# A change to a kernel

A Trainium2 kernel in raw Bass. Each change is traced through the code before it is run; then its result is given, and at the end why.

## The inputs

From the reference program:

~~~python
kernel_name = 'mk_adaln_attn_ffn_d1_seqx_r4_553b1d'
~~~

The reference program's inputs, by name, type and shape:

~~~text
x: float32 [8, 512, 256]
cond_1024: float32 [8, 256]
L0_cond_Wx: float32 [256, 256]
L0_cond_Wh: float32 [256, 256]
L0_cond_b: float32 [256]
L0_attn_A_log: float32 [64]
L0_attn_D: float32 [256]
L0_attn_C_re: float32 [256, 64]
L0_attn_C_im: float32 [256, 64]
L0_attn_log_dt: float32 [256]
L0_cond2_W_f: float32 [256, 256]
L0_cond2_b_f: float32 [256]
L0_cond2_W_i: float32 [256, 256]
L0_cond2_b_i: float32 [256]
L0_cond2_W_h: float32 [256, 256]
L0_cond2_b_h: float32 [256]
L0_ffn_router_w: float32 [256, 16]
L0_ffn_router_b: float32 [16]
L0_ffn_w_gate: float32 [16, 256, 352]
L0_ffn_w_up: float32 [16, 256, 352]
L0_ffn_w_down: float32 [16, 352, 256]
L0_ffn_sw_gate: float32 [256, 352]
L0_ffn_sw_up: float32 [256, 352]
L0_ffn_sw_down: float32 [352, 256]
~~~

## The kernel

This version passes the check below. Parts that the changes do not touch are left out, as marked.

~~~python
from contextlib import ExitStack
import concourse.bass as bass
from concourse import mybir
F32 = mybir.dt.float32
I32 = mybir.dt.int32
BF16 = mybir.dt.bfloat16
ACT = mybir.ActivationFunctionType
ALU = mybir.AluOpType
AX = mybir.AxisListType
P = 128
B, S, D = 8, 512, 256
C = D // P
TB = S // P
R = B * TB
Q = 32
J = P // Q
W = D // J
FILL = 256
G = 8
NST = 64
NH = NST // Q
NG = D // J
CG = 4
NCH = NG // CG
F = 352
FT = [(0, 128), (128, 128), (256, 96)]
NE, K = 16, 2
CAP = int(-(-1.25 * B * S * K // NE))
CT = CAP // P
HALF = CAP // 2
N = B * S
PIECES = 8
EPS = 1e-8
WARM = 16
TURNS = [[(0, t, 6, t) for t in range(4)], [(1, t, 7, t) for t in range(4)], [(c, 4, 6, c) for c in range(2)]]
EARLY = 2
def build(nc, x_tok, x_steps, h0_rec, h0_gate, wx_d, wh_d, b_rec_d, a_bc_d, a_q_d, dt_bc_d, dt_q_d, c_q_d, d_k_d,
          gate_w, gate_b, router_w, router_b, sh_gate, sh_up, sh_down, ex_gate, ex_up, ex_down,
          ident_d, consts_d, iota_t_d, tri_d, resets_d, iota_e_d, out, stage):
    k_pad = nc.dram_tensor("k_pad", [D, 2 * P], F32).ap()
    slots_in = nc.dram_tensor("slots_in", [NE * CAP, D], F32).ap()
    slots_out = nc.dram_tensor("slots_out", [NE * CAP, D], F32).ap()
    with ExitStack() as ctx:
        def sb(name, shape, dt=F32):
            return ctx.enter_context(nc.sbuf_tensor(name, shape, dt))
        def sem(name):
            return ctx.enter_context(nc.semaphore(name))
        xtok = sb("xtok", [P, R, D])
        big = sb("big", [P, R * D])
        uT = big[:, :].rearrange("p (k t b) -> p k t b", k=C, b=B)
        hidT = big[:, :].rearrange("p (c r t) -> p c r t", c=C, t=P)
        tok = sb("tok", [P, R * D])
        u_tok = tok[:, :].rearrange("p (g j r) -> p g j r", j=J, r=R)
        hid_tok = tok[:, :].rearrange("p (r d) -> p r d", d=D)
        mid = sb("mid", [P, R * D])
        x1T = mid[:, :].rearrange("p (c r t) -> p c r t", c=C, t=P)
        arena = sb("arena", [P, 11776])
        wx = sb("wx", [P, C, D])
        wh = sb("wh", [P, C, D])
        brow = sb("brow", [1, D])
        h0r = sb("h0r", [P, C, B])
        h0g = sb("h0g", [P, C, B])
        a_bc = sb("a_bc", [P, NST])
        a_q = sb("a_q", [P, NH])
        dt_bc = sb("dt_bc", [P, NG, J])
        dt_q = sb("dt_q", [P, NG])
# ... lines 67 to 75 left out
        consts = sb("consts", [P, 8])
        iota_t = sb("iota_t", [P, P])
        tri = sb("tri", [P, 2, P])
        resets = sb("resets", [P, NE, R])
        iota_e = sb("iota_e", [P, 2, NE])
        zero = sb("zero", [P, CT * D])
        xst = sb("xst", [P, 2, C, G, B])
        zt = sb("zt", [P, 2, W])
        hring = sb("hring", [P, 2 * G, C, B])
        def part(at, shape):
            n = 1
            for s in shape:
                n *= s
            v = arena[:, at:at + n]
            if len(shape) == 2:
                return v.rearrange("p (a b) -> p a b", a=shape[0])
            if len(shape) == 3:
                return v.rearrange("p (a b c) -> p a b c", a=shape[0], b=shape[1])
            if len(shape) == 4:
                return v.rearrange("p (a b c d) -> p a b c d", a=shape[0], b=shape[1], c=shape[2])
            return v
# ... lines 97 to 109 left out
        wt = part(7808, [2, R])
        lgT = part(8000, [2, 512])
        swg = part(9100, [C, F])
        swu = part(9804, [C, F])
        swd = part(10508, [3, D])
        sact3 = mid[:, 6400:7936].rearrange("p (f t) -> p f t", f=3)
        sup = mid[:, 3840:4864].rearrange("p (z t) -> p z t", z=2)
        ssil = part(8000, [2, 512])
        xg = mid[:, 0:2560].rearrange("p (z t d) -> p z t d", z=2, t=CT)
        xgT = mid[:, 2560:3840].rearrange("p (c t) -> p c t", c=C)
        eact = mid[:, 3840:5760].rearrange("p (f t) -> p f t", f=3)
        esil = mid[:, 5760:6400].rearrange("p (z t) -> p z t", z=2)
        yo = arena[:, 0:2560].rearrange("p (z t d) -> p z t d", z=2, t=CT)
        ewg = arena[:, 2560:3968].rearrange("p (z c f) -> p z c f", z=2, c=C)
        ewu = arena[:, 3968:5376].rearrange("p (z c f) -> p z c f", z=2, c=C)
        ewd = arena[:, 5376:6912].rearrange("p (z f d) -> p z f d", z=2, f=3)
        NGB = 8
        gath = mid[:, 0:NGB * D].rearrange("p (z d) -> p z d", z=NGB)
        ps = ctx.enter_context(nc.psum_tensor("ps", [P, 8, 512], F32))
        names = """s_const s_x s_ps0 s_zero s_dtm s_dta s_lam s_kq s_kqe s_kc s_kmm s_kev s_sum s_zt s_h s_xdone s_hist
            s_utr s_uev s_ust s_pa s_pe s_qa s_qe s_tmm s_st s_xc s_qmm s_y s_ytr s_x1 s_c s_out
            s_x1tr s_x1ev s_gmm s_fic s_r s_ap s_ip s_new s_q s_w s_cs s_hid s_htr s_hev s_hadd s_lg s_lge s_ltr s_z s_e s_cnt s_rank s_idx
            s_sw s_smm s_ssil s_sact s_sdn s_sacc s_sc s_zf
            s_xtr s_xev s_emm s_esil s_eact s_edn s_eev s_comb""".split()
        sems = {n: sem(n) for n in names}
        (s_const, s_x, s_ps0, s_zero, s_dtm, s_dta, s_lam, s_kq, s_kqe, s_kc, s_kmm, s_kev, s_sum, s_zt, s_h, s_xdone, s_hist,
         s_utr, s_uev, s_ust, s_pa, s_pe, s_qa, s_qe, s_tmm, s_st, s_xc, s_qmm, s_y, s_ytr, s_x1, s_c, s_out,
         s_x1tr, s_x1ev, s_gmm, s_fic, s_r, s_ap, s_ip, s_new, s_q, s_w, s_cs, s_hid, s_htr, s_hev, s_hadd, s_lg, s_lge, s_ltr, s_z, s_e, s_cnt, s_rank, s_idx,
         s_sw, s_smm, s_ssil, s_sact, s_sdn, s_sacc, s_sc, s_zf,
         s_xtr, s_xev, s_emm, s_esil, s_eact, s_edn, s_eev, s_comb) = [sems[n] for n in names]
        s_xs = [sem("s_xs0"), sem("s_xs1")]
        s_kst = sem("s_kst")
        s_late = sem("s_late")
        s_t0 = [sem("s_t00"), sem("s_t01")]
        s_yst = [sem("s_yst0"), sem("s_yst1")]
        s_ew = [sem("s_ew0"), sem("s_ew1")]
        s_xg = [sem("s_xg0"), sem("s_xg1")]
        s_g = [sem(f"s_g{i}") for i in range(NGB)]
        block = ctx.enter_context(nc.Block())
# ... lines 149 to 152 left out
        LOADED, LATE = 16 * len(loads), 16 * len(late)
        @block.sync
        def _(sp):
            for z in range(2):
                sp.dma_start(xst[:, z], x_steps[z]).then_inc(s_xs[z], 16)
            for dst, src in loads:
                sp.dma_start(dst[:], src).then_inc(s_const, 16)
            sp.wait_ge(s_zero, 1)
            sp.dma_start(k_pad[:, 0:P].rearrange("(c p) t -> p c t", p=P), zero[:, 0:C * P].rearrange("p (c t) -> p c t", c=C)).then_inc(s_kst, 16)
            sp.wait_ge(s_kst, 16)
            kv = k_pad[:, P:2 * P].rearrange("(c q j) t -> j c q t", c=J, j=CG)
            def ahead(i, z):
                sp.wait_ge(s_xdone, 2 * i + z + 1)
                sp.dma_start(xst[:, z], x_steps[bass.ds(2 * i + 2 + z, 1)].rearrange("o p k t b -> (o p) k t b")).then_inc(s_xs[z], 16)
            with sp.Fori(0, NCH) as i:
                for z in range(2):
                    ahead(i, z)
                sp.wait_ge(s_kev, i + 1)
                for j in range(CG):
                    sp.dma_start(kv[j, :, bass.ds(i, 1)].rearrange("c q t -> (c q) t"), ksb[Q * j:Q * j + J]).then_inc(s_kst, 16)
            with sp.Fori(NCH, NCH + PIECES) as i:
                for z in range(2):
                    ahead(i, z)
                sp.dma_start(xtok[:, bass.ds(i * (R // PIECES) - NCH * (R // PIECES), R // PIECES)], x_tok[:, bass.ds(i * (R // PIECES) - NCH * (R // PIECES), R // PIECES)]).then_inc(s_x, 16)
            with sp.Fori(NCH + PIECES, S // G // 2 - 1) as i:
                for z in range(2):
# ... lines 179 to 183 left out
            def toeplitz(z, chunk):
                for g in range(CG):
                    sp.dma_start(tp[:, z, g, :, 0:P], kt[:, :, bass.ds(chunk * CG + g, 1), :].rearrange("p j o t -> p j (o t)")).then_inc(s_t0[z], 16)
            for z in range(2):
                toeplitz(z, z)
            for e in range(NE):
                sp.dma_start(slots_in[e * CAP:(e + 1) * CAP].rearrange("(p t) d -> p (t d)", p=P), zero[:]).then_inc(s_zf, 16)
            with sp.Fori(1, NCH // 2) as i:
                for z in range(2):
# ... lines 193 to 199 left out
            if stage == 2:
                sp.wait_ge(s_hid, 2 * B)
                sp.dma_start(out.rearrange("p r d -> p (r d)"), big[:]).then_inc(s_out, 16)
                sp.wait_ge(s_out, 16)
                return
            sp.wait_ge(s_x1, NCH)
            sp.dma_start(swg, sh_gate).then_inc(s_sw, 16)
            sp.dma_start(swu, sh_up).then_inc(s_sw, 16)
            sp.dma_start(swd, sh_down).then_inc(s_sw, 16)
            def weights(z, e):
                sp.dma_start(ewg[:, z], ex_gate[bass.ds(e, 1)].rearrange("o p c f -> (o p) c f")).then_inc(s_ew[z], 16)
                sp.dma_start(ewu[:, z], ex_up[bass.ds(e, 1)].rearrange("o p c f -> (o p) c f")).then_inc(s_ew[z], 16)
                sp.dma_start(ewd[:, z], ex_down[bass.ds(e, 1)].rearrange("o p c f -> (o p) c f")).then_inc(s_ew[z], 16)
            def inputs(z, e):
                sp.dma_start(xg[:, z], slots_in[bass.ds(e * CAP, CAP)].rearrange("(t p) d -> p t d", p=P)).then_inc(s_xg[z], 16)
            sp.wait_ge(s_idx, 1)
            for z in range(2):
                weights(z, z)
            sp.wait_ge(s_sc, 16 * R * K)
            for z in range(2):
                inputs(z, z)
            def results(z, e):
                sp.dma_start(slots_out[bass.ds(e * CAP, CAP)].rearrange("(t p) d -> p t d", p=P), yo[:, z]).then_inc(s_yst[z], 16)
            with sp.Fori(0, NE // 2 - 1) as i:
                for z in range(2):
                    sp.wait_ge(s_xtr, 6 * i + 3 * z + 3)
                    inputs(z, 2 * i + z + 2)
                    sp.wait_ge(s_edn, 10 * i + 5 * z + 5)
                    weights(z, 2 * i + z + 2)
                    sp.wait_ge(s_eev, 10 * i + 5 * z + 5)
                    results(z, 2 * i + z)
            for z in range(2):
                sp.wait_ge(s_eev, 5 * (NE - 2 + z) + 5)
                results(z, NE - 2 + z)
            for r in range(R):
                sp.wait_ge(s_comb, 2 * r + 2)
                sp.dma_start(out[:, r], xtok[:, r]).then_inc(s_out, 16)
            sp.wait_ge(s_out, 16 * R)
        @block.gpsimd
        def _(pool):
            pool.memset(zero[:], 0.0).then_inc(s_zero, 1)
            def decay_args(z, chunk, done):
                d = dta_q[:, bass.ds(CG * chunk, CG), :].rearrange("p g h -> p (g h)")
                pool.tensor_tensor(qx[:, z], d.unsqueeze(2).to_broadcast([P, CG * NH, P]), iota_t[:].unsqueeze(1).to_broadcast([P, CG * NH, P]), ALU.mult).then_inc(done, 1)
            def power_args(z, chunk):
                pool.tensor_tensor(tp[:, z, :, :, P:P + NST].rearrange("p g j n -> p (g j) n"), dt_bc[:, bass.ds(CG * chunk, CG), :].rearrange("p g j -> p (g j)").unsqueeze(2).to_broadcast([P, CG * J, NST]),
                                   a_bc[:].unsqueeze(1).to_broadcast([P, CG * J, NST]), ALU.mult).then_inc(s_pa, 1)
            pool.wait_ge(s_const, LOADED)
            pool.wait_ge(s_dta, 1)
            decay_args(0, 0, s_kq)
            with pool.Fori(1, NCH) as i:
                pool.wait_ge(s_zero, 1)
                pool.wait_ge(s_kmm, i)
                decay_args(0, i, s_kq)
# ... lines 254 to 259 left out
            def conv_args(s, z):
                pool.wait_ge(s_zero, 1)
                pool.wait_ge(s_tmm, s + 1)
                power_args(z, s + 2)
                pool.wait_ge(s_zero, 1)
                pool.wait_ge(s_qmm, 2 * s + 2)
                decay_args(z, s + 2, s_qa)
# ... lines 267 to 269 left out
            if stage == 1:
                return
            def gate_products(n, b, z, first):
                v = lambda m: gbuf[:, z, m]
                pool.wait_ge(s_zero, 1)
                pool.wait_ge(s_r, n + 1)
                pool.tensor_tensor(v(4), v(0), v(2), ALU.mult).then_inc(s_ap, 1)
                pool.tensor_tensor(v(5), v(1), v(2), ALU.mult).then_inc(s_ip, 1)
                if not first:
                    hidden_sum(n - 1, b - (1 - z), 1 - z)
                pool.wait_ge(s_zero, 1)
                pool.wait_ge(s_ip, n + 1)
                pool.wait_ge(s_fic, 3 * n + 3)
                pool.tensor_tensor(v(5), v(5), v(3), ALU.mult).then_inc(s_new, 1)
                pool.wait_ge(s_zero, 1)
                pool.wait_ge(s_q, n + 1)
                pool.wait_ge(s_new, n + 1)
                pool.tensor_tensor(v(5), v(5), v(7), ALU.mult).then_inc(s_w, 1)
            def hidden_sum(n, b, z):
                pool.wait_ge(s_zero, 1)
                pool.wait_ge(s_cs, n + 1)
                pool.tensor_tensor(hidT[:, z, bass.ds(TB * b, TB), :].rearrange("p r t -> p (r t)"), gbuf[:, z, 7], gbuf[:, z, 6], ALU.add).then_inc(s_hid, 1)
            for z in range(2):
                gate_products(z, 0, z, z == 0)
# ... lines 294 to 299 left out
            for n in range(2 * B):
                b, c = n // 2, n % 2
                pool.wait_ge(s_hev, n + 1)
                pool.tensor_tensor(xtok[:, 4 * b:4 * b + 4, c * P:(c + 1) * P], xtok[:, 4 * b:4 * b + 4, c * P:(c + 1) * P],
                                   hid_tok[:, 4 * b:4 * b + 4, c * P:(c + 1) * P], ALU.add).then_inc(s_hadd, 1)
            for b in range(EARLY):
                for f, (f0, fw) in enumerate(FT):
                    nf = 3 * b + f
                    pool.wait_ge(s_ssil, nf + 1)
                    if b >= 1:
                        pool.wait_ge(s_sdn, b)
                    pool.tensor_tensor(sact3[0:fw, f], ssil[0:fw, nf % 2], sup[0:fw, nf % 2], ALU.mult).then_inc(s_sact, 1)
            pool.wait_ge(s_zf, 16 * NE)
            pool.wait_ge(s_idx, 1)
            for r in range(R):
                for k in range(K):
                    pool.indirect_dma_start(out=slots_in[:, :], out_offset=bass.IndirectOffsetOnAxis(ap=idx[:, k, r:r + 1], axis=0),
                                            in_=hid_tok[:, r, :], in_offset=None, bounds_check=NE * CAP - 1, oob_is_err=False).then_inc(s_sc, 16)
            for z in range(2):
                pool.wait_ge(s_yst[z], 8 * NE)
            for n in range(K * R):
                r, k = n // 2, n % 2
                if n >= NGB:
                    pool.wait_ge(s_comb, n - NGB + 1)
                pool.indirect_dma_start(out=gath[:, n % NGB], out_offset=None, in_=slots_out[:, :],
                                        in_offset=bass.IndirectOffsetOnAxis(ap=idx[:, 2 + k, r:r + 1], axis=0)).then_inc(s_g[n % NGB], 16)
        @block.tensor
        def _(pe):
            pe.wait_ge(s_ps0, 1)
            pe.wait_ge(s_zero, 1)
            zero16 = zero[:].bitcast(BF16)
            def keep_up(columns):
                nc.tensor.matmul(ps[:, 6, 0:columns], zero16[:, 0:P], zero16[:, 0:columns], start=True, stop=True)
            def kernel_sums():
                for h in range(NH):
                    for j in range(CG):
                        last = nc.tensor.matmul(ps[Q * j:Q * j + J, 2, 0:P], cblk[:, j, h], qx[:, 0, NH * j + h], start=h == 0, stop=h == NH - 1, tile_position=(0, Q * j))
                last.then_inc(s_kmm, 1)
            def xpart(bank, t):
                for k in range(C):
                    for j in range(J):
                        nc.tensor.matmul(ps[Q * j:Q * j + B, bank, t * W:(t + 1) * W], xst[:, bank, k, t], wx[:, k, j * W:(j + 1) * W],
                                         start=t == 0 and k == 0, stop=False, skip_group_check=True, tile_position=(0, Q * j))
                for j in range(J):
                    last = nc.tensor.matmul(ps[Q * j:Q * j + B, bank, t * W:(t + 1) * W], tri[0:1, 1, 0:B], brow[:, j * W:(j + 1) * W],
                                            start=False, stop=False, skip_group_check=True, tile_position=(0, Q * j))
                return last
# ... lines 347 to 352 left out
            last.then_inc(s_xdone, 1)
            def steps(i, bank, more, kernel):
                for t in range(G):
                    n = bank * G + t
# ... lines 357 to 374 left out
            IT = S // G // 2
# ... lines 376 to 423 left out
            def by_time(s, z, wait):
                pe.wait_ge(s_y, 2 * s + 2)
                if wait:
                    pe.wait_ge(s_x1, s - 1)
                for g in range(CG):
                    last = nc.tensor.transpose(ps[:, 4 + z, g * P:(g + 1) * P], ysb[:, z, g], ident[:])
                last.then_inc(s_ytr, 1)
                for _ in range(2):
                    keep_up(512)
# ... lines 433 to 450 left out
            def x1_turned(b):
                for c in range(C):
                    if b >= 3:
                        pe.wait_ge(s_hev, 2 * (b - 3) + c + 1)
                    elif b >= 1:
                        pe.wait_ge(s_x1ev, 2 * (b - 1) + c + 1)
                    for tb in range(TB):
                        last = nc.tensor.transpose(ps[:, 6 + c, tb * P:(tb + 1) * P], xtok[:, 4 * b + tb, c * P:(c + 1) * P], ident[:])
                    last.then_inc(s_x1tr, 1)
            def hid_turned(b):
                pe.wait_ge(s_hid, 2 * b + 2)
                for c in range(C):
                    pe.wait_ge(s_x1ev, min(2 * (b + 2) + c + 1, 2 * B))
                    if b >= B - 2:
                        pe.wait_ge(s_hev, 2 * (b - 1) + c + 1)
                    for tb in range(TB):
                        last = nc.tensor.transpose(ps[:, 6 + c, tb * P:(tb + 1) * P], hidT[:, c, 4 * b + tb, :], ident[:])
                    last.then_inc(s_htr, 1)
# ... lines 469 to 500 left out
            for b in range(B):
                for f, (f0, fw) in enumerate(FT):
                    if nf >= 2:
                        pe.wait_ge(s_sact, nf - 1)
                    for h, w in enumerate((swg, swu)):
                        for c in range(C):
                            last = nc.tensor.matmul(ps[0:fw, 2 * h + nf % 2, :], w[:, c, f0:f0 + fw], hidT[:, c, 4 * b:4 * b + 4, :].rearrange("p r t -> p (r t)"), start=c == 0, stop=c == C - 1)
                    last.then_inc(s_smm, 1)
                    nf += 1
                pe.wait_ge(s_sact, nf)
# ... lines 511 to 516 left out
                if b == 0:
# ... lines 518 to 520 left out
                    last.then_inc(s_rank, 1)
            def inputs_turned(i, z, units):
                pe.wait_ge(s_xg[z], 16 * i + 16)
                for u in units:
                    if u == 2:
                        pe.wait_ge(s_xev, 6 * i + 3 * z + 1)
                    for c, t, bank, at in TURNS[u]:
                        last = nc.tensor.transpose(ps[:, bank, at * P:(at + 1) * P], xg[:, z, t, c * P:(c + 1) * P], ident[:])
                    last.then_inc(s_xtr, 1)
            def expert(i, z, first, more):
                pe.wait_ge(s_xev, 6 * i + 3 * z + 3)
                pe.wait_ge(s_ew[z], 48 * i + 48)
                for m in range(6):
                    hf, f = m // 3, m % 3
                    f0, fw = FT[f]
                    if not (first and m < 2):
                        pe.wait_ge(s_eact, 12 * i + 6 * z + m - 1)
                    for h, w in enumerate((ewg, ewu)):
                        for c in range(C):
                            last = nc.tensor.matmul(ps[0:fw, 2 * h + m % 2, 0:HALF], w[:, z, c, f0:f0 + fw], xgT[:, c, hf * HALF:(hf + 1) * HALF], start=c == 0, stop=c == C - 1)
                    last.then_inc(s_emm, 1)
                if more:
                    inputs_turned(i + z, 1 - z, (0, 1))
                for t in range(CT):
                    pe.wait_ge(s_eact, 12 * i + 6 * z + (3 if (t + 1) * P <= HALF else 6))
                    if not (first and t < 2):
                        pe.wait_ge(s_eev, 10 * i + 5 * z + t - 1)
                    for f, (f0, fw) in enumerate(FT):
                        last = nc.tensor.matmul(ps[:, 4 + (z + t) % 2, 0:D], eact[0:fw, f, t * P:(t + 1) * P], ewd[0:fw, z, f], start=f == 0, stop=f == 2)
                    last.then_inc(s_edn, 1)
                    if more and t == 0:
                        inputs_turned(i + z, 1 - z, (2,))
            inputs_turned(0, 0, (0, 1, 2))
            for z in range(2):
                expert(0, z, z == 0, True)
            with pe.Fori(1, NE // 2 - 1) as i:
                for z in range(2):
                    expert(i, z, False, True)
# ... lines 559 to 561 left out
        def _(act):
# ... lines 563 to 570 left out
            def steps(i, kernel):
                for n in range(2 * G):
                    act.wait_ge(s_zt, 2 * G * i + n + 1)
                    nc.scalar.activation(hring[:, n], zt[:, n % 2].rearrange("p (k q) -> p k q", k=C)[:, :, 0:B], ACT.Tanh).then_inc(s_h, 1)
                    if kernel and 2 <= n < 2 + CG * NH:
                        if n == 2:
                            act.wait_ge(s_kq, i + 1)
                        last = nc.scalar.activation(qx[:, 0, n - 2], qx[:, 0, n - 2], ACT.Exp, scale=-1.0)
                        if n == 1 + CG * NH:
                            last.then_inc(s_kqe, 1)
# ... lines 581 to 584 left out
            def powers(s, z):
                act.wait_ge(s_pa, s + 1)
                nc.scalar.activation(tp[:, z, :, :, P:P + NST], tp[:, z, :, :, P:P + NST], ACT.Exp, scale=consts[:, 4:5]).then_inc(s_pe, 1)
            def decays(s, z):
                act.wait_ge(s_qa, s + 1)
                nc.scalar.activation(qx[:, z], qx[:, z], ACT.Exp, scale=-1.0).then_inc(s_qe, 1)
            def sums_out(s, z, wait):
                if wait:
                    act.wait_ge(s_ytr, s - 1)
                for hb in range(2):
                    act.wait_ge(s_qmm, 2 * s + hb + 1)
                    nc.scalar.activation(ysb[:, z, 2 * hb:2 * hb + 2], ps[:, 2 * z + hb, 0:2 * (P + NST)].rearrange("p (g t) -> p g t", g=2)[:, :, 0:P], ACT.Copy).then_inc(s_y, 1)
# ... lines 597 to 613 left out
            def x1_out(b):
                for c in range(C):
                    act.wait_ge(s_zero, 1)
                    act.wait_ge(s_x1tr, 2 * b + c + 1)
                    nc.scalar.activation(x1T[:, c, bass.ds(TB * b, TB), :], ps[:, 6 + c, :].rearrange("p (r t) -> p r t", r=TB), ACT.Copy).then_inc(s_x1ev, 1)
            def gates(n, z, wait):
                act.wait_ge(s_gmm, n + 1)
                if wait:
                    act.wait_ge(s_new, n - 1)
                for q, function in enumerate((ACT.Sigmoid, ACT.Sigmoid, ACT.Identity)):
                    nc.scalar.activation(gbuf[:, z, q if q < 2 else 3], ps[:, 3 * z + q, :], function, bias=gb[:, q, z:z + 1]).then_inc(s_fic, 1)
            def hid_out(b):
                for c in range(C):
                    act.wait_ge(s_zero, 1)
                    act.wait_ge(s_htr, 2 * b + c + 1)
                    nc.scalar.activation(hid_tok[:, bass.ds(TB * b, TB), c * P:(c + 1) * P], ps[:, 6 + c, :].rearrange("p (r d) -> p r d", r=TB), ACT.Copy).then_inc(s_hev, 1)
            x1_out(0)
            x1_out(1)
# ... lines 632 to 645 left out
            act.wait_ge(s_hid, 2 * B)
            nc.scalar.activation(lgT, ps[:, 0:2, :], ACT.Copy).then_inc(s_lge, 1)
            act.wait_ge(s_z, 1)
            nc.scalar.activation(rt[:, 1], rt[:, 1], ACT.Exp).then_inc(s_e, 1)
            act.preload_act_table(ACT.Silu)
            for nf in range(3 * B):
                fw = FT[nf % 3][1]
                act.wait_ge(s_smm, nf + 1)
                if nf >= 2:
                    act.wait_ge(s_sact, nf - 1)
                silu = nc.scalar.activation(ssil[0:fw, nf % 2], ps[0:fw, nf % 2, :], ACT.Silu)
                if nf < 3 * EARLY:
                    silu = nc.scalar.activation(sup[0:fw, nf % 2], ps[0:fw, 2 + nf % 2, :], ACT.Copy)
                silu.then_inc(s_ssil, 1)
            def expert(i, z, first):
                for m in range(6):
                    fw = FT[m % 3][1]
                    act.wait_ge(s_emm, 12 * i + 6 * z + m + 1)
                    if not (first and m < 2):
                        act.wait_ge(s_eact, 12 * i + 6 * z + m - 1)
                    nc.scalar.activation(esil[0:fw, m % 2], ps[0:fw, m % 2, 0:HALF], ACT.Silu).then_inc(s_esil, 1)
                for t in range(CT):
                    act.wait_ge(s_edn, 10 * i + 5 * z + t + 1)
                    if t == 0 and not first_two(i, z, first):
                        act.wait_ge(s_yst[z], 16 * i)
                    nc.scalar.activation(yo[:, z, t], ps[:, 4 + (z + t) % 2, 0:D], ACT.Copy).then_inc(s_eev, 1)
            def first_two(i, z, first):
                return isinstance(i, int) and i == 0
            expert(0, 0, True)
            expert(0, 1, False)
            with act.Fori(1, NE // 2) as i:
                for z in range(2):
                    expert(i, z, False)
        @block.vector
        def _(dve):
            chain = [0]
            def link(ins):
                ins.then_inc(s_c, 1)
                chain[0] = chain[0] + 1
                dve.wait_ge(s_c, chain[0])
            nc.vector.memset(ps[:, 0:4], 0.0).then_inc(s_ps0, 1)
            dve.wait_ge(s_const, LOADED)
            nc.vector.memset(xc[:], 0.0)
            nc.vector.tensor_copy(hring[:, 2 * G - 1], h0r[:]).then_inc(s_h, 1)
            dve.wait_ge(s_dtm, 4)
            nc.vector.tensor_tensor(dta_q[:], dt_q[:].unsqueeze(2).to_broadcast([P, NG, NH]), a_q[:].unsqueeze(1).to_broadcast([P, NG, NH]), ALU.mult).then_inc(s_dta, 1)
            def kernel_states(i):
                c = c_q[:, bass.ds(CG * i, CG), :].rearrange("p g h -> p (g h)")
                nc.vector.tensor_tensor(cblk.rearrange("p g h j -> p (g h) j"), c.unsqueeze(2).to_broadcast([P, CG * NH, J]), consts[:, 0:J].unsqueeze(1).to_broadcast([P, CG * NH, J]), ALU.mult).then_inc(s_kc, 1)
            def kernel_out(i):
                dve.wait_ge(s_kmm, i + 1)
                dve.wait_ge(s_kst, 16 * CG * i + 16)
                nc.vector.tensor_scalar(ksb[:, 1:P], ps[:, 2, 1:P], 1.0, None, ALU.mult)
                nc.vector.tensor_tensor(ksb[:, 0:1], ps[:, 2, 0:1], d_k[:, bass.ds(i, 1)], ALU.add).then_inc(s_kev, 1)
            IT = S // G // 2
            def keep(i, half):
                dve.wait_ge(s_h, 2 * G * i + G * half + G + 1)
                nc.vector.tensor_scalar(uT[:, :, bass.ds(i * (-2 * G) + (S - G - G * half), G), :], hring[:, G * half:G * half + G][:, ::-1].rearrange("p t k b -> p k t b"), 1.0, None, ALU.mult).then_inc(s_hist, 1)
            def turn(i, n):
                dve.wait_ge(s_sum, 2 * G * i + n + 1)
                bank, t = n // G, n % G
                nc.vector.transpose(zt[:, n % 2], ps[:, bank, t * W:(t + 1) * W]).then_inc(s_zt, 1)
            def steps(i, kernel):
                for n in range(2 * G):
                    turn(i, n)
                    if n == G:
                        keep(i, 0)
                    if kernel and n == 4:
                        kernel_states(i)
                    if kernel and n == 13:
                        kernel_out(i)
                keep(i, 1)
# ... lines 718 to 731 left out
            def states(z, chunk):
                nc.vector.tensor_scalar(ust[:, z].rearrange("p g j r -> p (g j r)"), u_tok[:, bass.ds(CG * chunk, CG)].rearrange("p g j r -> p (g j r)"), 1.0, None, ALU.mult).then_inc(s_ust, 1)
# ... lines 734 to 746 left out
            def add_x(chunk, z):
                dve.wait_ge(s_ytr, chunk + 1)
                for j in range(J):
                    xv = xtok[:, :, bass.ds(NG * j + CG * chunk, CG)].rearrange("p r g -> p g r")
                    last = nc.vector.tensor_tensor(xv, ps[:, 4 + z, :].rearrange("p (g j r) -> p j g r", g=CG, j=J)[:, j], xv, ALU.add)
                last.then_inc(s_x1, 1)
            dve.wait_ge(s_uev, 16)
            dve.wait_ge(s_x, 16 * PIECES)
            PER = 5
# ... lines 756 to 777 left out
            def sums(n, z):
                dve.wait_ge(s_w, n + 1)
                nc.vector.tensor_tensor_scan(gbuf[:, z, 7], gbuf[:, z, 5], zeros, 0.0, ALU.add, ALU.add).then_inc(s_cs, 1)
            def gate(n, b, z, first):
                v = lambda m: gbuf[:, z, m]
                dve.wait_ge(s_fic, 3 * n + 2)
                link(nc.vector.scalar_tensor_tensor(v(2), v(0), EPS, v(1), ALU.add, ALU.add))
                nc.vector.reciprocal(v(2), v(2)).then_inc(s_r, 1)
                if not first:
                    sums(n - 1, 1 - z)
                dve.wait_ge(s_ap, n + 1)
                link(nc.vector.tensor_scalar(v(4), v(4), EPS, None, ALU.add))
                nc.vector.tensor_tensor_scan(v(7)[:, ::-1], v(4)[:, ::-1], zeros, 1.0, ALU.mult, ALU.add).then_inc(s_q, 1)
                nc.vector.tensor_tensor_scan(v(6), v(4), zeros, h0g[:, z, bass.ds(b, 1)], ALU.mult, ALU.add)
# ... lines 792 to 802 left out
            def shared_sum(b):
                dve.wait_ge(s_sdn, b + 1)
                dve.wait_ge(s_hadd, 2 * b + 2)
                for q in range(2):
                    last = nc.vector.tensor_tensor(xtok[:, 4 * b + 2 * q:4 * b + 2 * q + 2, :], ps[:, 4 + q, :].rearrange("p (r d) -> p r d", r=2), xtok[:, 4 * b + 2 * q:4 * b + 2 * q + 2, :], ALU.add)
                last.then_inc(s_sacc, 1)
# ... lines 809 to 818 left out
            link(nc.vector.tensor_reduce(row(0), v(0), AX.X, ALU.max))
            nc.vector.tensor_tensor(v(1), v(0), wide(0), ALU.subtract).then_inc(s_z, 1)
            dve.wait_ge(s_e, 1)
            link(nc.vector.tensor_reduce(row(1), v(1), AX.X, ALU.add))
# ... lines 823 to 856 left out
            last.then_inc(s_idx, 1)
            for b in range(1, B):
                if b >= EARLY:
                    for f, (f0, fw) in enumerate(FT):
                        nf = 3 * b + f
                        dve.wait_ge(s_ssil, nf + 1)
                        dve.wait_ge(s_sdn, b)
                        nc.vector.tensor_tensor(sact3[0:fw, f], ssil[0:fw, nf % 2], ps[0:fw, 2 + nf % 2, :], ALU.mult).then_inc(s_sact, 1)
                shared_sum(b)
            def inputs_out(i, z, first):
                for u, tiles in enumerate(TURNS):
                    dve.wait_ge(s_xtr, 6 * i + 3 * z + u + 1)
                    if u == 0 and not first:
                        dve.wait_ge(s_emm, 12 * i + 6 * z)
                    c, t, bank, at = tiles[0]
                    n = len(tiles)
                    if u < 2:
                        ins = nc.vector.tensor_copy(xgT[:, u, 0:n * P], ps[:, bank, 0:n * P])
                    else:
                        ins = nc.vector.tensor_copy(xgT[:, :, t * P:(t + 1) * P], ps[:, bank, at * P:(at + n) * P].rearrange("p (c t) -> p c t", c=C))
                    ins.then_inc(s_xev, 1)
            def expert(i, z, first, more):
                for m in range(6):
                    hf, f = m // 3, m % 3
                    fw = FT[f][1]
                    dve.wait_ge(s_esil, 12 * i + 6 * z + m + 1)
                    if m == 0 and not first:
                        dve.wait_ge(s_edn, 10 * i + 5 * z)
                    nc.vector.tensor_tensor(eact[0:fw, f, hf * HALF:(hf + 1) * HALF], esil[0:fw, m % 2], ps[0:fw, 2 + m % 2, 0:HALF], ALU.mult).then_inc(s_eact, 1)
                if more:
                    inputs_out(i + z, 1 - z, False)
            inputs_out(0, 0, True)
            for z in range(2):
                expert(0, z, z == 0, True)
            with dve.Fori(1, NE // 2 - 1) as i:
                for z in range(2):
                    expert(i, z, False, True)
            for z in range(2):
                expert(NE // 2 - 1, z, False, z == 0)
            for n in range(K * R):
                r, k = n // 2, n % 2
                dve.wait_ge(s_g[n % NGB], 16 * (n // NGB) + 16)
                if k == 1:
                    dve.wait_ge(s_comb, n)
                nc.vector.scalar_tensor_tensor(xtok[:, r], gath[:, n % NGB], wt[:, k, r:r + 1], xtok[:, r], ALU.mult, ALU.add).then_inc(s_comb, 1)
STAGE = 0
def kernel(x, cond_1024, L0_cond_Wx, L0_cond_Wh, L0_cond_b, L0_attn_A_log, L0_attn_D, L0_attn_C_re, L0_attn_C_im,
           L0_attn_log_dt, L0_cond2_W_f, L0_cond2_b_f, L0_cond2_W_i, L0_cond2_b_i, L0_cond2_W_h, L0_cond2_b_h,
# ... lines 905 to 910 left out
    def rows(w):
        return np.asarray(w).reshape(C, P, -1).transpose(1, 0, 2)
    def rec(w):
        return np.asarray(w).reshape(J, C, Q, -1).transpose(0, 2, 1, 3).reshape(P, C, -1)
    def down(w):
        w = np.asarray(w)
        w = np.concatenate([w, np.zeros((3 * P - F, D), f32)])
        return w.reshape(3, P, D).transpose(1, 0, 2)
# ... lines 919 to 930 left out
    arrays = {
# ... lines 932 to 939 left out
        "a_q": np.tile(a_log.reshape(NH, Q).T, (J, 1)),
# ... lines 941 to 963 left out
    args = [nc.dram_tensor(n, a.shape, mybir.dt.from_np(a.dtype), kind="ExternalInput").ap() for n, a in arrays.items()]
    out = nc.dram_tensor("out", [P, R, D], F32, kind="ExternalOutput").ap()
# ... lines 966 to 971 left out
~~~

## The check

Each version is built for the chip and then run in the instruction-level simulator with its race detector on. The run must end, and the outputs must be finite and agree with the reference within bounds. A version can fail by a data race, a semaphore race, a deadlock, NaN or inf, wrong values, a read of memory that it has not written, or a refusal by the build. The simulator fills memory that was never written with NaN and refuses most reads of bytes that still belong to an earlier tile. The race detector takes semaphore waits and drains, with what follows from them, as order. Queue order serves between TensorE's matmuls and transposes, except in the row-tile case below; on another engine it does not order a compute instruction's write after an earlier compute instruction's read, whatever the distance. It also counts as data races, when nothing orders them, two engines on one PSUM bank and 32-partition quadrant, reads included; two matmuls from different row tiles of one tiling mode into one bank and quadrant; and two Pool instructions in which different Q7 cores both read or both write the same 16 partitions, the cores being counted from each operand's start partition. A wait on an engine's compute instruction covers its earlier compute instructions. Most reads of SBUF or PSUM bytes last written under another tensor's name are refused, padding included.

## Change 1, to the kernel above

~~~diff
--- before.py
+++ after.py
@@ -4,6 +4,7 @@
 F32 = mybir.dt.float32
 I32 = mybir.dt.int32
 BF16 = mybir.dt.bfloat16
+F32R = mybir.dt.float32r
 ACT = mybir.ActivationFunctionType
 ALU = mybir.AluOpType
 AX = mybir.AxisListType
@@ -28,6 +29,7 @@
 CAP = int(-(-1.25 * B * S * K // NE))
 CT = CAP // P
 HALF = CAP // 2
+EW = 2 * C * F + 3 * D
 N = B * S
 PIECES = 8
 EPS = 1e-8
@@ -46,15 +48,6 @@
         def sem(name):
             return ctx.enter_context(nc.semaphore(name))
         xtok = sb("xtok", [P, R, D])
-        big = sb("big", [P, R * D])
-        uT = big[:, :].rearrange("p (k t b) -> p k t b", k=C, b=B)
-        hidT = big[:, :].rearrange("p (c r t) -> p c r t", c=C, t=P)
-        tok = sb("tok", [P, R * D])
-        u_tok = tok[:, :].rearrange("p (g j r) -> p g j r", j=J, r=R)
-        hid_tok = tok[:, :].rearrange("p (r d) -> p r d", d=D)
-        mid = sb("mid", [P, R * D])
-        x1T = mid[:, :].rearrange("p (c r t) -> p c r t", c=C, t=P)
-        arena = sb("arena", [P, 11776])
         wx = sb("wx", [P, C, D])
         wh = sb("wh", [P, C, D])
         brow = sb("brow", [1, D])
@@ -82,6 +75,16 @@
         xst = sb("xst", [P, 2, C, G, B])
         zt = sb("zt", [P, 2, W])
         hring = sb("hring", [P, 2 * G, C, B])
+        shared = ExitStack()
+        big = shared.enter_context(nc.sbuf_tensor("big", [P, R * D], F32))
+        uT = big[:, :].rearrange("p (k t b) -> p k t b", k=C, b=B)
+        hidT = big[:, :].rearrange("p (c r t) -> p c r t", c=C, t=P)
+        tok = shared.enter_context(nc.sbuf_tensor("tok", [P, R * D], F32))
+        u_tok = tok[:, :].rearrange("p (g j r) -> p g j r", j=J, r=R)
+        hid_tok = tok[:, :].rearrange("p (r d) -> p r d", d=D)
+        mid = shared.enter_context(nc.sbuf_tensor("mid", [P, R * D], F32))
+        x1T = mid[:, :].rearrange("p (c r t) -> p c r t", c=C, t=P)
+        arena = shared.enter_context(nc.sbuf_tensor("arena", [P, 11776], F32))
         def part(at, shape):
             n = 1
             for s in shape:
@@ -116,27 +119,43 @@
         sup = mid[:, 3840:4864].rearrange("p (z t) -> p z t", z=2)
         ssil = part(8000, [2, 512])
         xg = mid[:, 0:2560].rearrange("p (z t d) -> p z t d", z=2, t=CT)
-        xgT = mid[:, 2560:3840].rearrange("p (c t) -> p c t", c=C)
-        eact = mid[:, 3840:5760].rearrange("p (f t) -> p f t", f=3)
-        esil = mid[:, 5760:6400].rearrange("p (z t) -> p z t", z=2)
+        esil = mid[:, 5120:5760].rearrange("p (z t) -> p z t", z=2)
+        eprod = mid[:, 5760:6400].rearrange("p (z t) -> p z t", z=2)
         yo = arena[:, 0:2560].rearrange("p (z t d) -> p z t d", z=2, t=CT)
-        ewg = arena[:, 2560:3968].rearrange("p (z c f) -> p z c f", z=2, c=C)
-        ewu = arena[:, 3968:5376].rearrange("p (z c f) -> p z c f", z=2, c=C)
-        ewd = arena[:, 5376:6912].rearrange("p (z f d) -> p z f d", z=2, f=3)
+        ew = arena[:, 2560:2560 + 2 * EW].rearrange("p (z w) -> p z w", z=2)
         NGB = 8
         gath = mid[:, 0:NGB * D].rearrange("p (z d) -> p z d", z=NGB)
+        shared.close()
+        def place(name, shape, dt=F32R):
+            return ctx.enter_context(nc.sbuf_tensor(name, shape, dt))
+        eact_hi = place("eact_hi", [P, 3, CAP])
+        eact_lo = place("eact_lo", [P, 3, CAP])
+        ew_lo1 = place("ew_lo1", [P, EW])
+        place("big_rest", [P, R * D - 6 * CAP - EW], F32)
+        ew_hi = place("ew_hi", [P, 2, EW])
+        ew_lo0 = place("ew_lo0", [P, EW])
+        place("tok_rest", [P, R * D - 3 * EW], F32)
+        place("mid_front", [P, 2 * CT * D], F32)
+        xgT_hi = place("xgT_hi", [P, C, CAP])
+        xgT_lo = place("xgT_lo", [P, C, CAP])
+        place("mid_rest", [P, R * D - 2 * CT * D - 2 * C * CAP], F32)
+        place("arena_all", [P, 11776], F32)
+        ew_lo = (ew_lo0, ew_lo1)
+        gate_of = lambda w: w[:, 0:C * F].rearrange("p (c f) -> p c f", c=C)
+        up_of = lambda w: w[:, C * F:2 * C * F].rearrange("p (c f) -> p c f", c=C)
+        down_of = lambda w: w[:, 2 * C * F:EW].rearrange("p (f d) -> p f d", f=3)
         ps = ctx.enter_context(nc.psum_tensor("ps", [P, 8, 512], F32))
         names = """s_const s_x s_ps0 s_zero s_dtm s_dta s_lam s_kq s_kqe s_kc s_kmm s_kev s_sum s_zt s_h s_xdone s_hist
             s_utr s_uev s_ust s_pa s_pe s_qa s_qe s_tmm s_st s_xc s_qmm s_y s_ytr s_x1 s_c s_out
             s_x1tr s_x1ev s_gmm s_fic s_r s_ap s_ip s_new s_q s_w s_cs s_hid s_htr s_hev s_hadd s_lg s_lge s_ltr s_z s_e s_cnt s_rank s_idx
             s_sw s_smm s_ssil s_sact s_sdn s_sacc s_sc s_zf
-            s_xtr s_xev s_emm s_esil s_eact s_edn s_eev s_comb""".split()
+            s_xtr s_xhi s_xev s_whi s_wlo s_emm s_esil s_eact s_ehi s_elo s_edn s_eev s_comb""".split()
         sems = {n: sem(n) for n in names}
         (s_const, s_x, s_ps0, s_zero, s_dtm, s_dta, s_lam, s_kq, s_kqe, s_kc, s_kmm, s_kev, s_sum, s_zt, s_h, s_xdone, s_hist,
          s_utr, s_uev, s_ust, s_pa, s_pe, s_qa, s_qe, s_tmm, s_st, s_xc, s_qmm, s_y, s_ytr, s_x1, s_c, s_out,
          s_x1tr, s_x1ev, s_gmm, s_fic, s_r, s_ap, s_ip, s_new, s_q, s_w, s_cs, s_hid, s_htr, s_hev, s_hadd, s_lg, s_lge, s_ltr, s_z, s_e, s_cnt, s_rank, s_idx,
          s_sw, s_smm, s_ssil, s_sact, s_sdn, s_sacc, s_sc, s_zf,
-         s_xtr, s_xev, s_emm, s_esil, s_eact, s_edn, s_eev, s_comb) = [sems[n] for n in names]
+         s_xtr, s_xhi, s_xev, s_whi, s_wlo, s_emm, s_esil, s_eact, s_ehi, s_elo, s_edn, s_eev, s_comb) = [sems[n] for n in names]
         s_xs = [sem("s_xs0"), sem("s_xs1")]
         s_kst = sem("s_kst")
         s_late = sem("s_late")
@@ -207,9 +226,9 @@
             sp.dma_start(swu, sh_up).then_inc(s_sw, 16)
             sp.dma_start(swd, sh_down).then_inc(s_sw, 16)
             def weights(z, e):
-                sp.dma_start(ewg[:, z], ex_gate[bass.ds(e, 1)].rearrange("o p c f -> (o p) c f")).then_inc(s_ew[z], 16)
-                sp.dma_start(ewu[:, z], ex_up[bass.ds(e, 1)].rearrange("o p c f -> (o p) c f")).then_inc(s_ew[z], 16)
-                sp.dma_start(ewd[:, z], ex_down[bass.ds(e, 1)].rearrange("o p c f -> (o p) c f")).then_inc(s_ew[z], 16)
+                sp.dma_start(gate_of(ew[:, z]), ex_gate[bass.ds(e, 1)].rearrange("o p c f -> (o p) c f")).then_inc(s_ew[z], 16)
+                sp.dma_start(up_of(ew[:, z]), ex_up[bass.ds(e, 1)].rearrange("o p c f -> (o p) c f")).then_inc(s_ew[z], 16)
+                sp.dma_start(down_of(ew[:, z]), ex_down[bass.ds(e, 1)].rearrange("o p c f -> (o p) c f")).then_inc(s_ew[z], 16)
             def inputs(z, e):
                 sp.dma_start(xg[:, z], slots_in[bass.ds(e * CAP, CAP)].rearrange("(t p) d -> p t d", p=P)).then_inc(s_xg[z], 16)
             sp.wait_ge(s_idx, 1)
@@ -224,7 +243,7 @@
                 for z in range(2):
                     sp.wait_ge(s_xtr, 6 * i + 3 * z + 3)
                     inputs(z, 2 * i + z + 2)
-                    sp.wait_ge(s_edn, 10 * i + 5 * z + 5)
+                    sp.wait_ge(s_wlo, 2 * i + z + 1)
                     weights(z, 2 * i + z + 2)
                     sp.wait_ge(s_eev, 10 * i + 5 * z + 5)
                     results(z, 2 * i + z)
@@ -315,6 +334,18 @@
                 for k in range(K):
                     pool.indirect_dma_start(out=slots_in[:, :], out_offset=bass.IndirectOffsetOnAxis(ap=idx[:, k, r:r + 1], axis=0),
                                             in_=hid_tok[:, r, :], in_offset=None, bounds_check=NE * CAP - 1, oob_is_err=False).then_inc(s_sc, 16)
+            def weights_lo(i, z, wait):
+                pool.wait_ge(s_zero, 1)
+                pool.wait_ge(s_whi, 2 * i + z + 1)
+                if wait:
+                    pool.wait_ge(s_edn, 10 * i + 5 * z - 5)
+                pool.tensor_tensor(ew_lo[z][:], ew[:, z], ew_hi[:, z].bitcast(F32), ALU.subtract).then_inc(s_wlo, 1)
+            pool.wait_ge(s_smm, 3 * B)
+            for z in range(2):
+                weights_lo(0, z, False)
+            with pool.Fori(1, NE // 2) as i:
+                for z in range(2):
+                    weights_lo(i, z, True)
             for z in range(2):
                 pool.wait_ge(s_yst[z], 8 * NE)
             for n in range(K * R):
@@ -529,24 +560,27 @@
                     last.then_inc(s_xtr, 1)
             def expert(i, z, first, more):
                 pe.wait_ge(s_xev, 6 * i + 3 * z + 3)
-                pe.wait_ge(s_ew[z], 48 * i + 48)
+                pe.wait_ge(s_wlo, 2 * i + z + 1)
                 for m in range(6):
                     hf, f = m // 3, m % 3
                     f0, fw = FT[f]
                     if not (first and m < 2):
                         pe.wait_ge(s_eact, 12 * i + 6 * z + m - 1)
-                    for h, w in enumerate((ewg, ewu)):
+                    for h, of in enumerate((gate_of, up_of)):
                         for c in range(C):
-                            last = nc.tensor.matmul(ps[0:fw, 2 * h + m % 2, 0:HALF], w[:, z, c, f0:f0 + fw], xgT[:, c, hf * HALF:(hf + 1) * HALF], start=c == 0, stop=c == C - 1)
+                            for p, (w, v) in enumerate(((ew_hi[:, z], xgT_hi), (ew_hi[:, z], xgT_lo), (ew_lo[z], xgT_hi))):
+                                last = nc.tensor.matmul(ps[0:fw, 2 * h + m % 2, 0:HALF], of(w)[:, c, f0:f0 + fw], v[:, c, hf * HALF:(hf + 1) * HALF],
+                                                        start=c == 0 and p == 0, stop=c == C - 1 and p == 2)
                     last.then_inc(s_emm, 1)
                 if more:
                     inputs_turned(i + z, 1 - z, (0, 1))
                 for t in range(CT):
-                    pe.wait_ge(s_eact, 12 * i + 6 * z + (3 if (t + 1) * P <= HALF else 6))
+                    pe.wait_ge(s_elo, 12 * i + 6 * z + (3 if (t + 1) * P <= HALF else 6))
                     if not (first and t < 2):
                         pe.wait_ge(s_eev, 10 * i + 5 * z + t - 1)
                     for f, (f0, fw) in enumerate(FT):
-                        last = nc.tensor.matmul(ps[:, 4 + (z + t) % 2, 0:D], eact[0:fw, f, t * P:(t + 1) * P], ewd[0:fw, z, f], start=f == 0, stop=f == 2)
+                        for p, (a, w) in enumerate(((eact_hi, ew_hi[:, z]), (eact_hi, ew_lo[z]), (eact_lo, ew_hi[:, z]))):
+                            last = nc.tensor.matmul(ps[:, 4 + (z + t) % 2, 0:D], a[0:fw, f, t * P:(t + 1) * P], down_of(w)[0:fw, f], start=f == 0 and p == 0, stop=f == 2 and p == 2)
                     last.then_inc(s_edn, 1)
                     if more and t == 0:
                         inputs_turned(i + z, 1 - z, (2,))
@@ -657,25 +691,63 @@
                 if nf < 3 * EARLY:
                     silu = nc.scalar.activation(sup[0:fw, nf % 2], ps[0:fw, 2 + nf % 2, :], ACT.Copy)
                 silu.then_inc(s_ssil, 1)
-            def expert(i, z, first):
+            def weights_hi(i, z, parts):
+                if 0 in parts:
+                    act.wait_ge(s_ew[z], 48 * i + 48)
+                for p in parts:
+                    at = (gate_of, up_of, down_of)[p]
+                    last = nc.scalar.activation(at(ew_hi[:, z]), at(ew[:, z]), ACT.Copy)
+                if 2 in parts:
+                    last.then_inc(s_whi, 1)
+            def inputs_hi(i, z, units):
+                for u in units:
+                    act.wait_ge(s_xtr, 6 * i + 3 * z + u + 1)
+                    c, t, bank, at = TURNS[u][0]
+                    n = len(TURNS[u])
+                    if u < 2:
+                        ins = nc.scalar.activation(xgT_hi[:, u, 0:n * P], ps[:, bank, 0:n * P], ACT.Copy)
+                    else:
+                        ins = nc.scalar.activation(xgT_hi[:, :, t * P:(t + 1) * P], ps[:, bank, at * P:(at + n) * P].rearrange("p (c t) -> p c t", c=C), ACT.Copy)
+                    ins.then_inc(s_xhi, 1)
+            def expert(i, z, first, more):
+                def product_hi(m):
+                    hf, f = m // 3, m % 3
+                    fw = FT[f][1]
+                    act.wait_ge(s_eact, 12 * i + 6 * z + m + 1)
+                    nc.scalar.activation(eact_hi[0:fw, f, hf * HALF:(hf + 1) * HALF], eprod[0:fw, m % 2], ACT.Copy).then_inc(s_ehi, 1)
+                def results_out(t):
+                    act.wait_ge(s_edn, 10 * i + 5 * z + t + 1)
+                    if t == 0 and not isinstance(i, int) or t == 0 and i > 0:
+                        act.wait_ge(s_yst[z], 16 * i)
+                    nc.scalar.activation(yo[:, z, t], ps[:, 4 + (z + t) % 2, 0:D], ACT.Copy).then_inc(s_eev, 1)
                 for m in range(6):
                     fw = FT[m % 3][1]
                     act.wait_ge(s_emm, 12 * i + 6 * z + m + 1)
                     if not (first and m < 2):
                         act.wait_ge(s_eact, 12 * i + 6 * z + m - 1)
                     nc.scalar.activation(esil[0:fw, m % 2], ps[0:fw, m % 2, 0:HALF], ACT.Silu).then_inc(s_esil, 1)
-                for t in range(CT):
-                    act.wait_ge(s_edn, 10 * i + 5 * z + t + 1)
-                    if t == 0 and not first_two(i, z, first):
-                        act.wait_ge(s_yst[z], 16 * i)
-                    nc.scalar.activation(yo[:, z, t], ps[:, 4 + (z + t) % 2, 0:D], ACT.Copy).then_inc(s_eev, 1)
-            def first_two(i, z, first):
-                return isinstance(i, int) and i == 0
-            expert(0, 0, True)
-            expert(0, 1, False)
-            with act.Fori(1, NE // 2) as i:
-                for z in range(2):
-                    expert(i, z, False)
+                    if m >= 1:
+                        product_hi(m - 1)
+                    if more and m >= 3:
+                        weights_hi(i + z, 1 - z, (m - 3,))
+                product_hi(5)
+                if more:
+                    inputs_hi(i + z, 1 - z, (0, 1))
+                results_out(0)
+                if more:
+                    inputs_hi(i + z, 1 - z, (2,))
+                for t in range(1, CT):
+                    results_out(t)
+            act.wait_ge(s_sc, 16 * R * K)
+            weights_hi(0, 0, (0, 1, 2))
+            inputs_hi(0, 0, (0, 1, 2))
+            for z in range(2):
+                expert(0, z, z == 0, True)
+            with act.Fori(1, NE // 2 - 1) as i:
+                for z in range(2):
+                    expert(i, z, False, True)
+            for z in range(2):
+                expert(NE // 2 - 1, z, False, z == 0)
         @block.vector
         def _(dve):
             chain = [0]
@@ -863,36 +935,41 @@
                         dve.wait_ge(s_sdn, b)
                         nc.vector.tensor_tensor(sact3[0:fw, f], ssil[0:fw, nf % 2], ps[0:fw, 2 + nf % 2, :], ALU.mult).then_inc(s_sact, 1)
                 shared_sum(b)
-            def inputs_out(i, z, first):
+            def inputs_lo(i, z):
                 for u, tiles in enumerate(TURNS):
-                    dve.wait_ge(s_xtr, 6 * i + 3 * z + u + 1)
-                    if u == 0 and not first:
-                        dve.wait_ge(s_emm, 12 * i + 6 * z)
+                    dve.wait_ge(s_xhi, 6 * i + 3 * z + u + 1)
                     c, t, bank, at = tiles[0]
                     n = len(tiles)
                     if u < 2:
-                        ins = nc.vector.tensor_copy(xgT[:, u, 0:n * P], ps[:, bank, 0:n * P])
+                        ins = nc.vector.tensor_tensor(xgT_lo[:, u, 0:n * P], ps[:, bank, 0:n * P], xgT_hi[:, u, 0:n * P].bitcast(F32), ALU.subtract)
                     else:
-                        ins = nc.vector.tensor_copy(xgT[:, :, t * P:(t + 1) * P], ps[:, bank, at * P:(at + n) * P].rearrange("p (c t) -> p c t", c=C))
+                        ins = nc.vector.tensor_tensor(xgT_lo[:, :, t * P:(t + 1) * P], ps[:, bank, at * P:(at + n) * P].rearrange("p (c t) -> p c t", c=C),
+                                                      xgT_hi[:, :, t * P:(t + 1) * P].bitcast(F32), ALU.subtract)
                     ins.then_inc(s_xev, 1)
-            def expert(i, z, first, more):
-                for m in range(6):
+            def expert(i, z, more):
+                def product_lo(m):
                     hf, f = m // 3, m % 3
                     fw = FT[f][1]
+                    dve.wait_ge(s_ehi, 12 * i + 6 * z + m + 1)
+                    at = slice(hf * HALF, (hf + 1) * HALF)
+                    nc.vector.tensor_tensor(eact_lo[0:fw, f, at], eprod[0:fw, m % 2], eact_hi[0:fw, f, at].bitcast(F32), ALU.subtract).then_inc(s_elo, 1)
+                for m in range(6):
+                    fw = FT[m % 3][1]
                     dve.wait_ge(s_esil, 12 * i + 6 * z + m + 1)
-                    if m == 0 and not first:
-                        dve.wait_ge(s_edn, 10 * i + 5 * z)
-                    nc.vector.tensor_tensor(eact[0:fw, f, hf * HALF:(hf + 1) * HALF], esil[0:fw, m % 2], ps[0:fw, 2 + m % 2, 0:HALF], ALU.mult).then_inc(s_eact, 1)
+                    nc.vector.tensor_tensor(eprod[0:fw, m % 2], esil[0:fw, m % 2], ps[0:fw, 2 + m % 2, 0:HALF], ALU.mult).then_inc(s_eact, 1)
+                    if m >= 1:
+                        product_lo(m - 1)
+                product_lo(5)
                 if more:
-                    inputs_out(i + z, 1 - z, False)
-            inputs_out(0, 0, True)
-            for z in range(2):
-                expert(0, z, z == 0, True)
+                    inputs_lo(i + z, 1 - z)
+            inputs_lo(0, 0)
+            for z in range(2):
+                expert(0, z, True)
             with dve.Fori(1, NE // 2 - 1) as i:
                 for z in range(2):
-                    expert(i, z, False, True)
-            for z in range(2):
-                expert(NE // 2 - 1, z, False, z == 0)
+                    expert(i, z, True)
+            for z in range(2):
+                expert(NE // 2 - 1, z, z == 0)
             for n in range(K * R):
                 r, k = n // 2, n % 2
                 dve.wait_ge(s_g[n % NGB], 16 * (n // NGB) + 16)
~~~

### Trace

1. Hunks in order.
- `F32R` and `EW = 2*2*352 + 3*256 = 2176` are added. CAP = 640, CT = 5, HALF = 320.
- `big`, `tok`, `mid`, `arena` move behind the other tensors into an ExitStack `shared`.
- `xgT`, `eact`, `ewg/ewu/ewd` go; `esil` moves to mid[5120:5760], `eprod` is mid[5760:6400], `ew` is arena[2560:6912]. `shared.close()` frees the four tensors and `place` allocates new names over them.
- New semaphores `s_xhi s_whi s_wlo s_ehi s_elo`.
- SP: weights land in `ew`; the reload waits `s_wlo` instead of `s_edn`.
- Pool: `weights_lo` writes `ew_lo[z]`.
- PE: three float32r matmuls per product; waits on `s_wlo`, `s_elo`.
- ACT: `weights_hi`, `inputs_hi`, `product_hi`, `results_out`.
- DVE: `inputs_lo`, `product_lo`; the waits on `s_emm` and `s_edn` are removed.

2. Overlay, in elements. Over `big` (8192): `eact_hi` 0:1920, `eact_lo` 1920:3840, `ew_lo1` 3840:6016, rest 2176. Over `tok`: `ew_hi` 0:4352, `ew_lo0` 4352:6528, rest 1664. Over `mid`: front 2560, `xgT_hi` 2560:3840, `xgT_lo` 3840:5120, rest 3072. Each group totals its old tensor, so the total space is unchanged. Whether the builder accepts access patterns of closed tensors is not visible in the printed lines.

3. Operand legality. The Trainium skill, page "DMA: Bandwidth & Descriptors", states that a float32r DMA destination always casts and needs the GpSimd queue. The SP DMAs write `ew` and `xg`, both F32 views, so the rule is not met here. Pool operands are all SBUF. `inputs_lo` takes one PSUM input. All SBUF inputs start at partition 0. On ACT, DVE and Pool writing float32r outputs, the Trainium skill does not say.

4. First writes over old data.
- `ew_hi` over `hid_tok`: read by the scatters and by the Pool adds before them. ACT has `act.wait_ge(s_sc, 16 * R * K)` = 1024 before `weights_hi(0, 0, ...)`.
- `ew_lo0` over `tok`: Pool waits `s_whi` >= 1, which follows that `s_sc` wait.
- `ew_lo1`, `eact_*` over `hidT`: last printed PE readers are the shared-expert matmuls; `pool.wait_ge(s_smm, 3 * B)` = 24 and ACT's own `s_smm` waits up to 24 cover them.
- `xgT_lo` over `sup` (mid 3840:4864): Pool reads increment `s_sact` 1..6; ACT waited `s_sact` >= 22 at nf = 23, and DVE writes only after `s_xhi`. `sact3` (6400:7936) lies outside the new names.
- Every read of a new name follows a write under that name: `ew_hi` is written in full by parts 0, 1, 2; `eact_*[0:fw]` is read at `[0:fw]`.

5. Counts, with e = 2i + z. `inputs_hi(i + z, 1 - z)` and `weights_hi(i + z, 1 - z)` address expert e+1: for z = 1, i+1 with slot 0 gives 6(i+1) = 3(e+1). `s_ew[z]` wait 48i+48: slot 0, i = 1 needs 96, the second load. `s_whi` and `s_wlo` reach 16; Pool's loop runs i = 1..7, last wait `s_whi` >= 16, given during expert 14. SP's last `s_wlo` wait is 2·6+1+1 = 14. The counts agree.

6. Can `weights_hi` for e+1 overwrite `ew_hi[:, 1-z]` while PE still reads it for e−1? It runs at m >= 3 of expert e, after `act.wait_ge(s_emm, 6e + m + 1)`; those matmuls follow all matmuls of e−1, and a wait covers the engine's earlier instructions. Pool's read of that slot for e−1 is ordered through PE's `s_wlo` wait. `ew_lo[z]` rewrite: `s_edn` >= 10i+5z−5 = 5(e−1), which is completion of expert e−2, the last reader. For e = 2 that is 5, for e = 15 it is 70. SP's reload of `ew[:, z]` waits `s_wlo` >= e+1, after both Pool's and ACT's reads. Closed.

7. Removed wait `s_emm` for the transposed inputs. `xgT_hi` for e+1 is written after `s_xtr` >= 3(e+1)+u+1; those transposes come after the six gate/up groups of e on PE, so their reads are covered. DVE's read of `xgT_hi` for e precedes PE's `s_xev` wait at the start of e. PSUM banks 6/7: ACT reads, then DVE after `s_xhi`; PE rewrites bank 6 for u = 2 after `s_xev` >= 3(e+1)+1, given after both reads.

8. Removed wait `s_edn`. `eact_hi` for e is written after `s_eact` >= 6e+m+1, from `s_esil`, from `s_emm` of e, which follows the down matmuls of e−1 on PE. `eact_lo` follows through `s_ehi`. DVE's read of `eact_hi` in e−1 is covered by the later DVE increment of `s_eact` that ACT waits on. Closed.

9. `eprod[:, m % 2]` is a two-slot ring written by DVE, read by ACT (`product_hi`) and DVE (`product_lo`). DVE order for expert 0: mult 0 (slot 0), mult 1 (slot 1), `product_lo(0)` (reads slot 0, `s_elo` = 1), wait `s_esil` >= 3, mult 2 (writes slot 0).
- ACT's read of slot 0: `product_lo(0)` waited `s_ehi` >= 1 earlier in DVE's stream, so mult 2 is ordered after it.
- Is DVE's own read ordered before DVE's write? Mult 2's only wait is `dve.wait_ge(s_esil, 12 * i + 6 * z + m + 1)` = 3. Silu 2 on ACT waited `s_emm` >= 3 and `s_eact` >= 1; before it `product_hi(0)` waited `s_eact` >= 1. PE's group 2 waited `s_eact` >= 1 and `s_xev` >= 3. All of these are DVE instructions issued before `product_lo(0)`. `s_elo` is waited on only by PE, at values 3 and 6, in the down loop. DVE has no wait on `s_elo` and no `link`.
- The check states that queue order on an engine other than TensorE does not order a compute instruction's write after an earlier compute instruction's read. So mult 2's write to `eprod[0:96, 0]` is unordered against the read of `eprod[0:128, 0]` in the directly preceding instruction. The same holds for m = 3, 4, 5 of every expert, including e = 15. At m = 0 of e >= 1 the pair is ordered through `s_xev` or `s_elo` and PE.

10. Deadlock check, briefly. ACT at m = 3 of expert 0 waits `s_ew[1]` >= 48, loaded early. At m = 3 of expert 1 it needs `s_ew[0]` >= 96; SP issues that after `s_xtr` >= 3 and `s_wlo` >= 1. Expert 3's weights come after SP's `s_eev` >= 5, `s_xtr` >= 6, `s_wlo` >= 2, all reached by the end of expert 0. Pool for e = 2 needs `s_edn` >= 5 only. No cycle appears.

11. `esil` ring: Silu m waits `s_eact` >= 6e+m−1, the mult that read the slot. Values: hi·hi + hi·lo + lo·hi drops only lo·lo, a small term.

12. Weighing. The write-after-read on `eprod` at m = 2 of expert 0 (step 9) is unordered on every schedule and follows from printed lines. A build refusal over float32r outputs or closed tensors would come earlier but is only possible, not shown. The forecast is a data race on `eprod` between `product_lo(0)` and the following mult on VectorE.

Verdict before the run: it fails with a data race (chance of passing: 10 in 100).

### Result

The version failed with a data race.

~~~text
RaceCondition: Single-core race (core 0)
WRITE(mid) without proper synchronization with prior op READ(mid) which is DVE instruction #1077, but this WRITE is only synchronized with DVE instructions through #1075.
Prior Instruction I-6101 : DVE TensorTensor wait:S[s_ehi]>=1 out=[dt.float32r@eact_lo_set:[[1920, 128], [1, 320]]] in=[dt.float32@mid_set+5760:[[8192, 128], [1, 320]], dt.float32@eact_hi_set:[[1920, 128], [1, 320]]] op=AluOpType.subtract  update:S[s_elo]++1
Current Instruction I-6103 : DVE TensorTensor wait:S[s_esil]>=3 out=[dt.float32@mid_set+5760:[[8192, 96], [1, 320]]] in=[dt.float32@mid_set+5120:[[8192, 96], [1, 320]], dt.float32@ps_set+1024:[[4096, 96], [1, 320]]] op=AluOpType.mult  update:S[s_eact]++1
~~~

## Trying a fix

Step 9 found this fault. I-6101 is `product_lo(0)`, reading `mid` from 5760 as DVE #1077; I-6103 is mult 2, overwriting that slot after only `s_esil` >= 3, synchronized through #1075. Mults 2 to 5 need a DVE wait on `s_elo`.

~~~diff
--- before.py
+++ after.py
@@ -957,4 +957,6 @@
                     fw = FT[m % 3][1]
                     dve.wait_ge(s_esil, 12 * i + 6 * z + m + 1)
+                    if m >= 2:
+                        dve.wait_ge(s_elo, 12 * i + 6 * z + m - 1)
                     nc.vector.tensor_tensor(eprod[0:fw, m % 2], esil[0:fw, m % 2], ps[0:fw, 2 + m % 2, 0:HALF], ALU.mult).then_inc(s_eact, 1)
                     if m >= 1:
~~~

Before mult m, `product_lo(m - 2)` has been issued and raises `s_elo` to 6e + m - 1, so the wait covers the last read of the slot and needs nothing later: no deadlock. Mults 0 and 1 stay ordered through PE's wait for 6e. No space changes. A later float32r value or an ordering against left-out users of the overlaid bytes could still fail; the printed waits cover the known ones, so passing is likelier. Chance of passing: 82 in 100.

The patched version passed the check.

The pass confirms that the `s_elo` wait removes the reported race and exposes no further failure in this check; the patched version was not run on a chip. It is a cure: each of mults 2 to 5 now follows completion of the read of its slot. The change stays whole. Given up is any overlap of `product_lo(m - 2)` with the mult after it. That the mults "need a DVE wait" is too strict: a wait on ACT for `s_elo` >= 6e + m - 1 before Silu m, for m from 2 to 5, would order them too by the printed lines, since mult m waits for that Silu (not run).

## Why change 1 failed

The deciding rule is the check's: outside TensorE, queue order does not order a compute instruction's write after an earlier compute instruction's read. Before the change VectorE wrote `eact` and did not read it, so it had no read of its own to wait for, and waits on other engines were enough.

Harm on a chip is unsettled (not run): the stale data that the Trainium skill, page "VectorE: DVE Perf Modes", reports without a semaphore is for a read after a write, the opposite order.

The trace in hindsight. The forecast was right, by the real cause, and step 9 decided it. Step 10's "needs `s_edn` >= 5 only" is wrong: Pool also waits there for `s_whi` >= 3, which ACT meets during expert 1 and which adds no cycle. Step 4 rested partly on left-out lines, since it covered only the printed readers of `hidT` and `tok`. Its claim that `sact3` lies outside the new names is wrong: by the sizes in step 2 it lies under `mid_rest` (mid 5120:8192), but no printed line reads or writes that name. The doubts of steps 2, 3 and 12, on access patterns of closed tensors and on float32r outputs from ACT, DVE and Pool, are settled for the builder and simulator: this version built, and the patched version passed with those lines unchanged. That pass also agrees with the counts in steps 5 to 8; the chip was not run.

To carry over. When a change makes an engine other than TensorE both read and rewrite the same bytes, check for each rewrite that a semaphore wait, direct or through another engine, or a drain covers that engine's own last read of them, and not only the reads of other engines.
